# A change to a kernel

A Trainium2 kernel in raw Bass. Each change is traced through the code before it is run; then its result is given, and at the end why.

## The inputs

From the reference program:

~~~python
kernel_name = 'mk_flamingo_gated_d1_seqx_r8_ab13e3'
~~~

The reference program's inputs, by name, type and shape:

~~~text
x: float32 [16, 64, 128]
ctx_1024: float32 [16, 64, 128]
g_xattn: float32 [1]
g_ffn: float32 [1]
L0_xattn_Wk: float32 [128, 128]
L0_xattn_Wv: float32 [128, 128]
L0_xattn_bv: float32 [128]
L0_xattn_Wq: float32 [128, 128]
L0_xattn_bq: float32 [128]
L0_xattn_Wo: float32 [128, 128]
L0_xattn_bo: float32 [128]
L0_ffn_gate_w: float32 [8, 128]
L0_ffn_w1: float32 [512, 8, 128]
L0_ffn_b1: float32 [8, 512]
L0_ffn_w2: float32 [128, 8, 512]
L0_ffn_b2: float32 [8, 128]
~~~

## The kernel

This version passes the check below. Parts that the changes do not touch are left out, as marked.

~~~python
from contextlib import ExitStack
import concourse.bass as bass
from concourse import mybir
ALU = mybir.AluOpType
ACT = mybir.ActivationFunctionType
AX_X = mybir.AxisListType.X
F32, F16, BF16 = mybir.dt.float32, mybir.dt.float16, mybir.dt.bfloat16
I32, U32 = mybir.dt.int32, mybir.dt.uint32
P = 128
# ... lines 10 to 17 stand in the diff
HALVES = 2
SLOT_TILE = HALVES * P
EDGES = TOKENS // SLOT_TILE
REGION = TOKENS + SLOT_TILE
RUNS = P // EXPERTS
PAD_RUN = SLOT_TILE // RUNS
PAD_ROW = EXPERTS * REGION
N_TILES = (SLOTS - EXPERTS) // SLOT_TILE + EXPERTS
AHEAD = 12
ROW = P + 2
TARGET, GATE = P, P + 1
NO_TARGET = 4 * SLOTS
EPS = 1e-5
WSCALE = 16.0
SCORE_SCALE = float(P) ** -0.5
(NORM_T, COPY_NORM_T, QUERIES, COPY_QUERIES, SCORES, MAXIMUM, EXPONENT, PROBS_T, COPY_PROBS_T, ATTEND, RESIDUAL,
 CENTRED_T, COPY_CENTRED_T, ROUTE, CHOOSE, RANKS, FILL, SEND) = range(18)
SKEW = 3
STEPS = SKEW * (GROUPS - 1) + SEND + 1
W1_STEPS, W2_STEPS = [1, 13, 15, 17], [19, 21, 23, 25]
W1_LO_STEPS, W2_LO_STEPS = [], []
WQ, WK, WV, WOT, GATEW, BQ, BV, BO, GX, GF, B1 = 0, P, 2 * P, 3 * P, 4 * P, 4 * P + 8, 4 * P + 9, 4 * P + 10, 5 * P + 10, 5 * P + 11, 5 * P + 12
WCOLS = B1 + EXPERTS * BLOCKS
def gated_block(nc, x, ctx_t, wpack, b2, w1, w2, out):
    ctx = ExitStack()
    with ctx:
        def sb(name, shape, dt):
            return ctx.enter_context(nc.sbuf_tensor(name, shape, dt))
        def sem(name):
            return ctx.enter_context(nc.semaphore(name))
        rows_dram = nc.dram_tensor("dispatched", [PAD_ROW + SLOT_TILE, ROW], I32, kind="Internal").ap()
        results_dram = nc.dram_tensor("results", [SLOTS, P], F32, kind="Internal").ap()
        ident = sb("ident", [P, P], F32)
        ident16 = sb("ident16", [P, P], F16)
        before = sb("before", [P, P], BF16)
        ones = sb("ones", [P, P], BF16)
        iota_i = sb("iota_i", [P, EXPERTS], I32)
        region_i = sb("region_i", [P, EXPERTS], I32)
        region = sb("region", [P, EXPERTS], F32)
        target = sb("target", [P, TILES, TOP_K], I32)
        pad_rows = sb("pad_rows", [P, PAD_RUN, ROW], I32)
        run_sel = sb("run_sel", [P, EXPERTS], F32)
        run_i = sb("run_i", [P, EXPERTS], I32)
# ... lines 61 to 67 left out
        tile_i = sb("tile_i", [1, N_TILES, EXPERTS], I32)
        tile_no = sb("tile_no", [1, N_TILES, EXPERTS], F32)
        edge_i = sb("edge_i", [1, EXPERTS, EDGES], I32)
        edge = sb("edge", [1, EXPERTS, EDGES], F32)
        upto = sb("upto", [1, EXPERTS, EXPERTS], F32)
        x_sb = sb("x_sb", [P, TILES, P], F32)
        ctx_sb = sb("ctx_sb", [P, TOKENS], F32)
        wp = sb("wp", [P, WCOLS], F32)
        b2_in = sb("b2_in", [33, EXPERTS * P], F32)
        w1_sb = sb("w1_sb", [P, EXPERTS, FF], F32)
# ... lines 78 to 82 left out
        b2_hi = sb("b2_hi", [33, EXPERTS * P], F16)
        b2_16 = sb("b2_16", [33, EXPERTS, P], F16)
        fused = sb("fused", [P, 3 * P + 1], F32)
        tanhs = sb("tanhs", [P, 2], F32)
        out_bias = sb("out_bias", [P, P], F32)
        x_bias = sb("x_bias", [P, TILES, P], F32)
        stats = sb("stats", [P, TILES, 6], F32)
        meanvar = sb("meanvar", [P, TILES, 2], F32)
        var_eps = sb("var_eps", [P, TILES], F32)
        rstd = sb("rstd", [P, TILES], F32)
        xn = sb("xn", [P, TILES, P], F32)
# ... lines 94 to 111 stand in the diff
        choice = sb("choice", [P, TILES, TOP_K, EXPERTS], F32)
        chosen = sb("chosen", [P, TILES, EXPERTS], BF16)
        shifted = sb("shifted", [P, TILES, EXPERTS], F32)
        exps = sb("exps", [P, TILES, EXPERTS], F32)
        exp_sum = sb("exp_sum", [P, TILES], F32)
        exp_rec = sb("exp_rec", [P, TILES], F32)
        gate_scale = sb("gate_scale", [P, 1], F32)
        place = sb("place", [P, TILES, EXPERTS], F32)
        place_k = sb("place_k", [P, TILES, TOP_K, EXPERTS], F32)
        slot_f = sb("slot_f", [P, TILES, TOP_K], F32)
        slot = sb("slot", [P, TOP_K * TILES], U32)
        rows = sb("rows", [P, TILES, TOP_K, ROW], I32)
        counts = sb("counts", [1, EXPERTS], F32)
        over = sb("over", [1, EXPERTS, EDGES], F32)
# ... lines 126 to 128 left out
        past = sb("past", [1, N_TILES, EXPERTS], F32)
        past_n = sb("past_n", [1, N_TILES, EXPERTS], F32)
        tile_e = sb("tile_e", [1, N_TILES], F32)
        tile_base = sb("tile_base", [1, N_TILES], F32)
        tile_row = sb("tile_row", [1, N_TILES], F32)
        tile_row2 = sb("tile_row2", [1, N_TILES], F32)
        tile_rows = sb("tile_rows", [1, N_TILES], I32)
        tile_experts = sb("tile_experts", [1, N_TILES], I32)
        in_rows = sb("in_rows", [P, 2, HALVES, ROW], I32)
        xs_t = sb("xs_t", [P, 2, 2, SLOT_TILE], F16)
        hid = sb("hid", [P, 2, BLOCKS, SLOT_TILE], F32)
        hid_hi = sb("hid_hi", [P, 2, BLOCKS, SLOT_TILE], F16)
        hid_lo = sb("hid_lo", [P, 2, BLOCKS, SLOT_TILE], F16)
        y_sb = sb("y_sb", [P, N_TILES, HALVES, P], F32)
        aims = sb("aims", [P, N_TILES, HALVES, 2], I32)
        row_parts, in_parts = rows[:].bitcast(F16), in_rows[:].bitcast(F16)
        res = sb("res", [P, TILES, TOP_K, P], F32)
        out_sb = sb("out_sb", [P, TILES, P], F32)
        bank = [ctx.enter_context(nc.psum_tensor(f"bank{i}", [P, 512], F32)) for i in range(8)]
        once = bank[0]
        v_bank = [bank[1], bank[5]]
        once = bank[0]
        xnt_bank = bank[4]
        q_bank = bank[7]
# ... lines 153 to 166 stand in the diff
        dve = sem("dve")
        var_ok, rstd_ok, xn_ok = sem("var_ok"), sem("rstd_ok"), sem("xn_ok")
        v_ps, v_ok, v_ones = sem("v_ps"), sem("v_ok"), sem("v_ones")
        xnt_ps, xnt_ok, q_ps, q_ok = sem("xnt_ps"), sem("xnt_ok"), sem("q_ps"), sem("q_ok")
        s_ps, sub_ok, prob_ok = sem("s_ps"), sem("sub_ok"), sem("prob_ok")
        pt_ps, pt_ok, o_ps = sem("pt_ps"), sem("pt_ok"), sem("o_ps")
        var2_ok, rstd2_ok, centred_ok = sem("var2_ok"), sem("rstd2_ok"), sem("centred_ok")
        ct_ps, ct_ok, logit_ps = sem("ct_ps"), sem("ct_ok"), sem("logit_ps")
        chosen_ok, rank_ps, shift_ok, exps_ok = sem("chosen_ok"), sem("rank_ps"), sem("shift_ok"), sem("exps_ok")
        hi_ok, row_ok = sem("hi_ok"), sem("row_ok")
        group_done = sem("group_done")
        sent = sem("sent")
        padded, pads_ok, filled = sem("padded"), sem("pads_ok"), sem("filled")
        count_ps, table_ok = sem("count_ps"), sem("table_ok")
        w1hi_ok, w1_ok, w2hi_ok, w2_ok, b2_ok = sem("w1hi_ok"), sem("w1_ok"), sem("w2hi_ok"), sem("w2_ok"), sem("b2_ok")
        loaded = [sem(f"loaded{i}") for i in range(2)]
        xs_in_ps, xs_ok, hid_in_ps, hid_hi_ok, hid_ok, hid_lo_ok = sem("xs_in_ps"), sem("xs_ok"), sem("hid_in_ps"), sem("hid_hi_ok"), sem("hid_ok"), sem("hid_lo_ok")
        y_in_ps, y_ok, row_read = sem("y_in_ps"), sem("y_ok"), sem("row_read")
        scattered = sem("scattered")
        ld_res, out_ok, stored = [sem(f"ld_res{i}") for i in range(4)], sem("out_ok"), sem("stored")
        x_view = x.rearrange("(t p) d -> p t d", p=P)
# ... lines 188 to 207 stand in the diff
            sp.wait_ge(table_ok, 1)
            first = [sp.value_load(tile_rows[0:1, t:t + 1], min_val=0, max_val=PAD_ROW) for t in range(2)]
            sp.wait_ge(sent, 16 * SLOTS // P)
            sp.wait_ge(filled, 16)
            sp.wait_ge(padded, 16)
            def load_rows(at, s):
                sp.dma_start(in_rows[:, s, :, :], rows_dram[bass.ds(at, SLOT_TILE), :].rearrange("(p r) c -> p r c", r=HALVES)).then_inc(loaded[s], 16)
            def next_rows(t, s):
                at = sp.value_load(tile_rows[0:1, bass.ds(t, 1)], min_val=0, max_val=PAD_ROW)
                sp.wait_ge(row_read, t - 1)
                load_rows(at, s)
            load_rows(first[0], 0)
            load_rows(first[1], 1)
            with sp.Fori(1, N_TILES // 2) as k:
                next_rows(2 * k, 0)
                next_rows(2 * k + 1, 1)
            next_rows(N_TILES - 1, 0)
            sp.wait_ge(scattered, 16 * HALVES * N_TILES)
            for i in range(4):
                q = slice(2 * i, 2 * i + 2)
                sp.dma_start(res[:, q, :, :], res_view[:, q, :, :]).then_inc(ld_res[i], 16)
            for i in range(4):
                q = slice(2 * i, 2 * i + 2)
                sp.wait_ge(out_ok, i + 1)
                sp.dma_start(out_view[:, q, :], out_sb[:, q, :]).then_inc(stored, 16)
# ... lines 233 to 239 stand in the diff
                                            rows[:, t, k, :], None).then_inc(sent, 16)
        @block.gpsimd
        def _(pool):
            pool.memset(ident[:], 0.0).then_inc(pool_set, 1)
            pool.memset(minus_half[:], -0.5).then_inc(pool_set, 1)
# ... lines 245 to 256 stand in the diff
                pool.tensor_tensor(rstd[:, h], var_eps[:, h], minus_half[:, h], ALU.pow).then_inc(rstd_ok, 1)
            pool.memset(probs[:], 0.0).then_inc(probs_zero, 1)
            for m in (ident16, out_sel):
                pool.memset(m[:], 0.0).then_inc(pool_set, 1)
# ... lines 261 to 267 stand in the diff
                               pattern=[[1, P]], channel_multiplier=-1).then_inc(pool_set, 1)
            pool.affine_select(out=upto[:], in_=upto[:], compare_op=ALU.is_ge, fill=0.0, base=0,
                               pattern=[[1, EXPERTS], [-1, EXPERTS]], channel_multiplier=0).then_inc(pool_set, 1)
            pool.affine_select(out=run_sel[:], in_=run_sel[:], compare_op=ALU.is_ge, fill=0.0, base=0,
# ... lines 272 to 288 stand in the diff
                pool.tensor_tensor(rstd2[:, group(g)], var_eps2[:, group(g)], minus_half[:, group(g)], ALU.pow).then_inc(rstd2_ok, 1)
            for step in range(STEPS):
                for g in range(GROUPS):
                    stage = step - SKEW * g
                    if stage == CENTRED_T:
                        rstd_of(g)
                    elif stage == SEND:
                        send(pool, g)
            pool.wait_ge(pads_ok, 1)
            pool.indirect_dma_start(rows_dram.rearrange("s (c one) -> (s c) one", one=1),
# ... lines 299 to 301 left out
            for t in range(N_TILES):
# ... lines 303 to 308 left out
        def _(act):
            act.dma_start(wp[:], wpack).then_inc(ld_w, 16)
            act.wait_ge(ld_w, 16)
            act.activation(tanhs[:], wp[:, GX:GF + 1], ACT.Tanh).then_inc(tanh_ok, 1)
            act.wait_ge(fused_ps, 1)
            act.activation(fused[:, 0:P], once[:, 0:P], ACT.Copy)
            act.wait_ge(tanh_ok, 1)
            act.activation(fused[:, P:2 * P], once[:, P:2 * P], ACT.Copy, scale=tanhs[:, 0:1])
            act.activation(fused[:, 2 * P:3 * P + 1], once[:, 2 * P:3 * P + 1], ACT.Copy).then_inc(fused_ok, 1)
            for h in range(2):
# ... lines 319 to 348 stand in the diff
                act.wait_ge(shift_ok, g + 1)
                act.activation(exps[:, group(g), :], shifted[:, group(g), :], ACT.Exp).then_inc(exps_ok, 1)
            def weights_hi(to, at, loaded_all, made, i):
                act.wait_ge(loaded_all, 16)
                q = experts_of(i)
                act.activation(to[:, q], at[:, q], ACT.Copy, scale=WSCALE).then_inc(made, 1)
            act.wait_ge(probs_zero, 1)
            for step in range(STEPS):
                for g in range(GROUPS):
                    stage = step - SKEW * g
# ... lines 359 to 371 left out
                if step in W1_STEPS:
                    weights_hi(w1_hi, w1_sb, ld_w1, w1hi_ok, W1_STEPS.index(step))
                if step in W2_STEPS:
                    weights_hi(w2_hi, w2_sb, ld_w2, w2hi_ok, W2_STEPS.index(step))
            b1 = wp[:, B1:B1 + EXPERTS * BLOCKS].rearrange("p (e b) -> p e b", b=BLOCKS)
            def gelu(t, s, first=False):
# ... lines 378 to 380 left out
                for b in range(BLOCKS):
                    if b % 2 == 0:
                        act.wait_ge(hid_in_ps, 2 * t + b // 2 + 1)
                    psum = hid_ps[s][b // 2][:, b % 2 * SLOT_TILE:(b % 2 + 1) * SLOT_TILE]
                    act.activation(hid[:, s, b, :], psum, ACT.Gelu_apprx_tanh, bias=b1[:, bass.ds(e, 1), b:b + 1],
                                   scale=1.0 / WSCALE).then_inc(hid_ok, 1)
                    if b % 2:
                        act.wait_ge(hid_ok, BLOCKS * t + b + 1)
                        act.activation(hid_hi[:, s, b - 1:b + 1, :], hid[:, s, b - 1:b + 1, :], ACT.Copy).then_inc(hid_hi_ok, 1)
# ... lines 390 to 392 left out
            with act.Fori(1, N_TILES // 2) as k:
                gelu(2 * k, 0)
                gelu(2 * k + 1, 1)
            gelu(N_TILES - 1, 0)
        @block.tensor
        def _(pe):
            pe.wait_ge(ld_w, 16)
            pe.wait_ge(dve_set, 1)
            ps = once
            pe.matmul(ps[:, 0:P], wp[:, WQ:WQ + P], wp[:, WK:WK + P], start=True, stop=True)
            pe.matmul(ps[:, P:2 * P], wp[:, WV:WV + P], wp[:, WOT:WOT + P], start=True, stop=True)
            pe.matmul(ps[:, 2 * P:2 * P + 1], wp[:, WK:WK + P], wp[:, BQ:BQ + 1], start=True, stop=True)
            pe.matmul(ps[:, 2 * P + 1:3 * P + 1], out_bias[:], wp[:, WOT:WOT + P], start=True, stop=True).then_inc(fused_ps, 1)
            def values(h):
                if h == 0:
                    pe.wait_ge(ld_ctx, 16)
                for j in range(HALF):
                    t = h * HALF + j
                    mm = pe.matmul(v_bank[h][:, j * P:(j + 1) * P], ctx_sb[:, t * P:(t + 1) * P], fused[:, P:2 * P],
# ... lines 412 to 436 stand in the diff
                mm.then_inc(s_ps, 1)
            def probs_t(g):
# ... lines 439 to 476 stand in the diff
                        mm = pe.matmul(turn[g % 2][:, at:at + EXPERTS], ones[:], chosen[:, u, :], start=False, stop=u == t - 1)
                mm.then_inc(rank_ps, 1)
            pe.wait_ge(fused_ok, 1)
            for h in range(2):
                values(h)
            pe.wait_ge(ident_ok, 1)
            for step in range(STEPS):
                for g in range(GROUPS):
                    stage = step - SKEW * g
                    if stage == NORM_T:
# ... lines 487 to 501 left out
            for t in range(TILES):
                mm = pe.matmul(xnt_bank[:, COUNT:COUNT + EXPERTS], ones[:], chosen[:, t, :],
                               start=t == 0, stop=t == TILES - 1)
            mm.then_inc(count_ps, 1)
            def expert_of(t):
                return pe.value_load(tile_experts[0:1, t:t + 1], min_val=0, max_val=EXPERTS - 1)
            def turn_rows(t):
# ... lines 509 to 515 left out
                for r in range(HALVES):
                    mm = pe.transpose(to[:, SLOT_TILE + r * P:SLOT_TILE + (r + 1) * P], in_parts[:, s, r, P:2 * P], ident16[:])
                mm.then_inc(xs_in_ps, 1)
            def hidden(t, e):
# ... lines 520 to 524 left out
                for b in range(BLOCKS):
                    to = hid_ps[s][b // 2][:, b % 2 * SLOT_TILE:(b % 2 + 1) * SLOT_TILE]
                    pe.matmul(to, w1_hi[:, bass.ds(e, 1), b * P:(b + 1) * P], hi, start=True, stop=False)
                    pe.matmul(to, w1_hi[:, bass.ds(e, 1), b * P:(b + 1) * P], lo, start=False, stop=False)
                    mm = pe.matmul(to, w1_lo[:, bass.ds(e, 1), b * P:(b + 1) * P], hi, start=False, stop=True)
                    if b % 2:
                        mm.then_inc(hid_in_ps, 1)
            def output(t, e):
# ... lines 533 to 536 left out
                for r in range(HALVES):
                    pe.matmul(y_ps[r][:, 0:P], out_sel[:], b2_16[:, bass.ds(e, 1), :], start=True, stop=False)
# ... lines 539 to 541 left out
                                  start=False, stop=False)
                for b in range(BLOCKS):
                    if b % 2 == 0:
                        pe.wait_ge(hid_lo_ok, 2 * t + b // 2 + 1)
                    for r in range(HALVES):
                        pe.matmul(y_ps[r][:, 0:P], hid_hi[:, s, b, r * P:(r + 1) * P], w2_hi[:, bass.ds(e, 1), b * P:(b + 1) * P],
                                  start=False, stop=False)
                        mm = pe.matmul(y_ps[r][:, 0:P], hid_lo[:, s, b, r * P:(r + 1) * P], w2_hi[:, bass.ds(e, 1), b * P:(b + 1) * P],
                                       start=False, stop=b == BLOCKS - 1)
                mm.then_inc(y_in_ps, 1)
# ... lines 552 to 559 stand in the diff
                if t + 1 < N_TILES:
                    turn_rows(t + 1)
                hidden(t, experts[t])
                if len(experts) < N_TILES:
                    experts.append(expert_of(len(experts)))
                if t:
                    output(t - 1, experts[t - 1])
            output(N_TILES - 1, experts[N_TILES - 1])
        @block.vector
        def _(v):
            done = 0
            def then(instruction):
                nonlocal done
                instruction.then_inc(dve, 1)
                done += 1
                return done
            v.memset(b2_in[:], 0.0).then_inc(zeroed, 1)
            v.memset(ones[:], 1.0)
            v.memset(v_sb[:, :, P:P + 1], 1.0).then_inc(v_ones, 1)
            then(v.memset(b2_16[:], 0.0))
            v.wait_ge(ld_w, 16)
            v.tensor_copy(out_bias[:], wp[:, BV:BV + 1].to_broadcast((P, P))).then_inc(dve_set, 1)
            for i in range(2):
# ... lines 583 to 589 left out
                v.wait_ge(dve, n)
                h = slice(i * HALF, (i + 1) * HALF)
                v.tensor_scalar(var_eps[:, h], meanvar[:, h, 1], EPS, None, ALU.add).then_inc(var_ok, 1)
            for t in range(TILES):
                v.wait_ge(rstd_ok, t // HALF + 1)
                v.tensor_scalar(xn[:, t, :], x_sb[:, t, :], meanvar[:, t, 0:1], rstd[:, t:t + 1],
                                ALU.subtract, ALU.mult).then_inc(xn_ok, 1)
            v.wait_ge(fused_ok, 1)
            n = then(v.tensor_tensor(out_bias[:], fused[:, 2 * P + 1:3 * P + 1], wp[:, BO:BO + P], ALU.add))
            v.wait_ge(dve, n)
# ... lines 600 to 660 stand in the diff
            def fill_rows_of(g):
                v.wait_ge(exps_ok, g + 1)
                n = then(v.tensor_reduce(exp_sum[:, group(g)], exps[:, group(g), :], AX_X, ALU.add))
                v.wait_ge(dve, n)
# ... lines 665 to 681 stand in the diff
                v.wait_ge(hi_made, i + 1)
                v.scalar_tensor_tensor(to[:, q, :], at[:, q, :], WSCALE, hi[:, q, :], ALU.mult, ALU.subtract).then_inc(made_lo, 1)
            v.wait_ge(dve, made)
            for step in range(STEPS):
                for g in range(GROUPS):
                    stage = step - SKEW * g
                    if stage == MAXIMUM:
                        score_max(g)
                    elif stage == RESIDUAL:
# ... lines 691 to 697 left out
                if step in W1_LO_STEPS:
                    weights_lo(w1_lo, w1_sb, w1_hi, w1hi_ok, w1_ok, W1_LO_STEPS.index(step))
                if step in W2_LO_STEPS:
                    weights_lo(w2_lo, w2_sb, w2_hi, w2hi_ok, w2_ok, W2_LO_STEPS.index(step))
            v.wait_ge(count_ps, 1)
            then(v.tensor_copy(counts[:], xnt_bank[0:1, COUNT:COUNT + EXPERTS]))
            n = then(v.tensor_tensor(run_row[:], xnt_bank[:, COUNT:COUNT + EXPERTS], run_from[:], ALU.add))
            v.wait_ge(dve, n)
            then(v.tensor_tensor(run_word[:], run_row[:], run_sel[:], ALU.mult))
            n = then(v.tensor_tensor(over[:], counts[:, :, None].to_broadcast((1, EXPERTS, EDGES)), edge[:], ALU.is_gt))
            v.wait_ge(dve, n)
            then(v.tensor_reduce(pad_at[:], run_word[:], AX_X, ALU.add))
            n = then(v.tensor_reduce(n_tiles[:], over[:], AX_X, ALU.add))
            v.wait_ge(dve, n)
            v.tensor_copy(pad_slot[:], pad_at[:]).then_inc(pads_ok, 1)
            n = then(v.tensor_tensor(upto_n[:], upto[:], n_tiles[:, None, :].to_broadcast((1, EXPERTS, EXPERTS)), ALU.mult))
            v.wait_ge(dve, n)
            n = then(v.tensor_reduce(ends[:], upto_n[:], AX_X, ALU.add))
            v.wait_ge(dve, n)
            n = then(v.tensor_tensor(past[:], tile_no[:], ends[:, None, :].to_broadcast((1, N_TILES, EXPERTS)), ALU.is_ge))
            v.wait_ge(dve, n)
            then(v.tensor_reduce(tile_e[:], past[:], AX_X, ALU.add))
            n = then(v.tensor_tensor(past_n[:], past[:], n_tiles[:, None, :].to_broadcast((1, N_TILES, EXPERTS)), ALU.mult))
            v.wait_ge(dve, n)
            n = then(v.tensor_reduce(tile_base[:], past_n[:], AX_X, ALU.add))
            v.wait_ge(dve, n)
            then(v.tensor_scalar(tile_experts[:], tile_e[:], float(EXPERTS - 1), None, ALU.min))
            n = then(v.tensor_tensor(tile_row[:], tile_no[:, :, 0], tile_base[:], ALU.subtract))
            v.wait_ge(dve, n)
            n = then(v.tensor_scalar(tile_row2[:], tile_e[:], float(REGION // SLOT_TILE), None, ALU.mult))
            v.wait_ge(dve, n)
# ... lines 729 to 744 stand in the diff
                    v.wait_ge(hid_in_ps, t - 1)
                v.tensor_copy(xs_t[:, s, :, :], xs_ps[s][:, :].bitcast(F16)[:, 0:2 * SLOT_TILE].rearrange("p (c s) -> p c s", c=2)).then_inc(xs_ok, 1)
                v.tensor_copy(aims[:, t, :, :], in_rows[:, s, :, TARGET:GATE + 1]).then_inc(row_read, 1)
            def low_part(t, s, first=False):
                if not first:
                    v.wait_ge(y_in_ps, t - 1)
                for i in range(2):
                    v.wait_ge(hid_hi_ok, 2 * t + i + 1)
                    b = slice(2 * i, 2 * i + 2)
                    v.tensor_tensor(hid_lo[:, s, b, :], hid[:, s, b, :], hid_hi[:, s, b, :], ALU.subtract).then_inc(hid_lo_ok, 1)
            def gated(t, s):
                v.wait_ge(y_in_ps, t + 1)
                v.wait_ge(row_read, t + 1)
                for r in range(HALVES):
                    m = v.tensor_scalar(y_sb[:, t, r, :], y_ps[r][:, 0:P], aims[:].bitcast(F32)[:, t, r, 1:2], None, ALU.mult)
# ... lines 760 to 762 left out
            for t in range(N_TILES):
                low_part(t, t % 2, t < 2)
                if t + 2 < N_TILES:
                    copy_rows(t + 2, t % 2)
                gated(t, t % 2)
            for i in range(4):
                q = slice(2 * i, 2 * i + 2)
                v.wait_ge(ld_res[i], 16)
                n = then(v.tensor_tensor(out_sb[:, q, :], x1[:, q, :], res[:, q, 0, :], ALU.add))
                v.wait_ge(dve, n)
                v.tensor_tensor(out_sb[:, q, :], out_sb[:, q, :], res[:, q, 1, :], ALU.add).then_inc(out_ok, 1)
def kernel(**inputs):
# ... lines 775 to 783 left out
    arrays = {
        "x": a["x"].reshape(TOKENS, P),
        "ctx_t": a["ctx_1024"].reshape(TOKENS, P).T,
        "wpack": np.concatenate(wide, axis=1),
        "b2": a["L0_ffn_b2"].reshape(1, EXPERTS * P),
        "w1": a["L0_ffn_w1"].transpose(2, 1, 0),
# ... lines 790 to 795 left out
    out = nc.dram_tensor("out", (TOKENS, P), F32, kind="ExternalOutput").ap()
    gated_block(nc, *args, out)
    result = run_bass_kernel_spmd(nc, [arrays], core_ids=[0])
    return result.results[0]["out"].reshape(BATCH, SEQ, P)
~~~

## The check

Each version is built for the chip and then run in the instruction-level simulator with its race detector on. The run must end, and the outputs must be finite and agree with the reference within bounds. A version can fail by a data race, a semaphore race, a deadlock, NaN or inf, wrong values, a read of memory that it has not written, or a refusal by the build. The simulator fills memory that was never written with NaN and refuses most reads of bytes that still belong to an earlier tile.

## Change 1, to the kernel above

~~~diff
--- before.py
+++ after.py
@@ -10,8 +10,10 @@
 BATCH, SEQ = 16, 64
 TOKENS = BATCH * SEQ
 TILES = TOKENS // P
-GROUP = 2
-GROUPS = TILES // GROUP
+SIZES = [3, 3, 2]
+GROUPS = len(SIZES)
+STARTS = [sum(SIZES[:g]) for g in range(GROUPS + 1)]
+PARTS = 4
 EXPERTS, TOP_K, FF = 8, 2, 512
 BLOCKS = FF // P
 SLOTS = TOP_K * TOKENS
@@ -94,18 +96,18 @@
         xn_t = sb("xn_t", [P, TOKENS], F32)
         q_t = sb("q_t", [P, TOKENS], F32)
         v_sb = sb("v_sb", [P, TILES, P + 1], F32)
-        s_max = sb("s_max", [P, GROUPS, GROUP], F32)
-        s_sub = sb("s_sub", [P, GROUPS, GROUP, SEQ], F32)
+        s_max = sb("s_max", [P, TILES], F32)
+        s_sub = sb("s_sub", [P, TILES, SEQ], F32)
         probs = sb("probs", [P, TILES, P], F32)
-        p_t = sb("p_t", [P, GROUPS, GROUP * P], F32)
-        rden = sb("rden", [P, GROUPS, GROUP], F32)
+        p_t = sb("p_t", [P, TOKENS], F32)
+        rden = sb("rden", [P, TILES], F32)
         x1 = sb("x1", [P, TILES, P], F32)
         stats2 = sb("stats2", [P, TILES, 6], F32)
         meanvar2 = sb("meanvar2", [P, TILES, 2], F32)
         var_eps2 = sb("var_eps2", [P, TILES], F32)
         rstd2 = sb("rstd2", [P, TILES], F32)
         centred = sb("centred", [P, TILES, P], F32)
-        centred_t = sb("centred_t", [P, GROUPS, GROUP * P], F32)
+        centred_t = sb("centred_t", [P, TOKENS], F32)
         logits = sb("logits", [P, TILES, EXPERTS], F32)
         sorted_l = sb("sorted_l", [P, TILES, EXPERTS], F32)
         index = sb("index", [P, TILES, EXPERTS], U32)
@@ -153,14 +155,15 @@
         turn = [bank[1], bank[5]]
         probs_bank = [bank[2], bank[6]]
         score = [bank[3], bank[0]]
-        LOGIT, RANK, COUNT = 408, 432, 0
+        LOGIT = max(SIZES) * P
+        RANK, COUNT = LOGIT + max(SIZES) * EXPERTS, 0
         xs_ps = [bank[0], bank[4]]
         hid_ps = [[bank[1], bank[3]], [bank[5], bank[7]]]
         y_ps = [bank[2], bank[6]]
         ld_x, ld_ctx, ld_w = [sem(f"ld_x{i}") for i in range(2)], sem("ld_ctx"), sem("ld_w")
         ld_b, ld_w1, ld_w2 = sem("ld_b"), sem("ld_w1"), sem("ld_w2")
         pool_set, ident_ok, probs_zero, consts = sem("pool_set"), sem("ident_ok"), sem("probs_zero"), sem("consts")
-        dve_set, pads_set = sem("dve_set"), sem("pads_set")
+        dve_set, pads_set, iotas = sem("dve_set"), sem("pads_set"), sem("iotas")
         zeroed = sem("zeroed")
         fused_ps, fused_ok, tanh_ok = sem("fused_ps"), sem("fused_ok"), sem("tanh_ok")
         bias_ok, xbias_ok = sem("bias_ok"), sem("xbias_ok")
@@ -188,20 +191,24 @@
         out_view = out.rearrange("(t p) d -> p t d", p=P)
         res_view = results_dram.rearrange("(t k p) d -> p t k d", p=P, k=TOP_K)
         HALF = TILES // 2
-        def experts_of(g):
-            return slice(g * EXPERTS // GROUPS, (g + 1) * EXPERTS // GROUPS)
+        def experts_of(i):
+            return slice(i * EXPERTS // PARTS, (i + 1) * EXPERTS // PARTS)
         def group(g):
-            return slice(g * GROUP, (g + 1) * GROUP)
+            return slice(STARTS[g], STARTS[g + 1])
+        def tiles_of(g):
+            return range(STARTS[g], STARTS[g + 1])
+        def tokens(g):
+            return slice(STARTS[g] * P, STARTS[g + 1] * P)
         block = ctx.enter_context(nc.Block())
         @block.sync
         def _(sp):
             for i in range(2):
                 sp.dma_start(x_sb[:, i * HALF:(i + 1) * HALF, :], x_view[:, i * HALF:(i + 1) * HALF, :]).then_inc(ld_x[i], 16)
             sp.dma_start(ctx_sb[:], ctx_t).then_inc(ld_ctx, 16)
-            sp.dma_start(w1_sb[:], w1).then_inc(ld_w1, 16)
             sp.wait_ge(zeroed, 1)
             for i in range(2):
                 sp.dma_start(b2_in[32 * i:32 * i + 1, :], b2).then_inc(ld_b, 16)
+            sp.dma_start(w1_sb[:], w1).then_inc(ld_w1, 16)
             sp.dma_start(w2_sb[:], w2).then_inc(ld_w2, 16)
             sp.wait_ge(pads_set, 1)
             sp.dma_start(rows_dram[PAD_ROW:PAD_ROW + SLOT_TILE, :].rearrange("(p r) c -> p r c", r=HALVES), pad_rows[:, 0:HALVES, :]).then_inc(padded, 16)
@@ -233,7 +240,7 @@
             sp.wait_ge(stored, 64)
         def send(pool, g):
             pool.wait_ge(row_ok, g + 1)
-            for t in range(g * GROUP, (g + 1) * GROUP):
+            for t in tiles_of(g):
                 for k in range(TOP_K):
                     j = TOP_K * t + k
                     pool.indirect_dma_start(rows_dram, bass.IndirectOffsetOnAxis(ap=slot[:, j:j + 1], axis=0),
@@ -245,12 +252,12 @@
             pool.wait_ge(pool_set, 2)
             pool.affine_select(out=ident[:], in_=ident[:], compare_op=ALU.not_equal, fill=1.0, base=0,
                                pattern=[[-1, P]], channel_multiplier=1).then_inc(ident_ok, 1)
-            pool.iota(iota_i[:], [[1, EXPERTS]], base=0, channel_multiplier=0).then_inc(pool_set, 1)
-            pool.iota(region_i[:], [[REGION, EXPERTS]], base=0, channel_multiplier=0).then_inc(pool_set, 1)
-            pool.iota(target[:], [[TOP_K * P, TILES], [P, TOP_K]], base=0, channel_multiplier=1).then_inc(pool_set, 1)
-            pool.iota(tile_i[:], [[1, N_TILES], [0, EXPERTS]], base=0, channel_multiplier=0).then_inc(pool_set, 1)
-            pool.iota(run_i[:], [[REGION - SLOT_TILE, EXPERTS]], base=0, channel_multiplier=PAD_RUN).then_inc(pool_set, 1)
-            pool.iota(edge_i[:], [[0, EXPERTS], [SLOT_TILE, EDGES]], base=0, channel_multiplier=0).then_inc(pool_set, 1)
+            pool.iota(iota_i[:], [[1, EXPERTS]], base=0, channel_multiplier=0).then_inc(iotas, 1)
+            pool.iota(region_i[:], [[REGION, EXPERTS]], base=0, channel_multiplier=0).then_inc(iotas, 1)
+            pool.iota(target[:], [[TOP_K * P, TILES], [P, TOP_K]], base=0, channel_multiplier=1).then_inc(iotas, 1)
+            pool.iota(tile_i[:], [[1, N_TILES], [0, EXPERTS]], base=0, channel_multiplier=0).then_inc(iotas, 1)
+            pool.iota(run_i[:], [[REGION - SLOT_TILE, EXPERTS]], base=0, channel_multiplier=PAD_RUN).then_inc(iotas, 1)
+            pool.iota(edge_i[:], [[0, EXPERTS], [SLOT_TILE, EDGES]], base=0, channel_multiplier=0).then_inc(iotas, 1)
             for i in range(2):
                 h = slice(i * HALF, (i + 1) * HALF)
                 pool.wait_ge(var_ok, i + 1)
@@ -261,7 +268,7 @@
             pool.memset(before[:], 1.0).then_inc(pool_set, 1)
             pool.memset(upto[:], 1.0).then_inc(pool_set, 1)
             pool.memset(run_sel[:], float(ROW)).then_inc(pool_set, 1)
-            pool.wait_ge(pool_set, 13)
+            pool.wait_ge(pool_set, 7)
             pool.affine_select(out=ident16[:], in_=ident16[:], compare_op=ALU.not_equal, fill=1.0, base=0,
                                pattern=[[-1, P]], channel_multiplier=1).then_inc(pool_set, 1)
             pool.affine_select(out=before[:], in_=before[:], compare_op=ALU.is_gt, fill=0.0, base=0,
@@ -272,17 +279,17 @@
                                pattern=[[-RUNS, EXPERTS]], channel_multiplier=1).then_inc(pool_set, 1)
             for i in range(2):
                 if i:
-                    pool.wait_ge(pool_set, 18)
+                    pool.wait_ge(pool_set, 12)
                 pool.affine_select(out=out_sel[:], in_=out_sel[:], compare_op=ALU.not_equal, fill=1.0,
                                    base=-32 * i, pattern=[[0, P]], channel_multiplier=1).then_inc(pool_set, 1)
             pool.affine_select(out=run_sel[:], in_=run_sel[:], compare_op=ALU.is_ge, fill=0.0, base=RUNS - 1,
                                pattern=[[RUNS, EXPERTS]], channel_multiplier=-1).then_inc(pool_set, 1)
-            pool.wait_ge(pool_set, 20)
+            pool.wait_ge(pool_set, 14)
             pool.engine_nop().then_inc(consts, 1)
             pool.wait_ge(bias_ok, 1)
             pool.tensor_tensor(x_bias[:], x_sb[:], out_bias[:, None, :].to_broadcast((P, TILES, P)), ALU.add).then_inc(xbias_ok, 1)
             pool.memset(pad_rows[:], 0).then_inc(pool_set, 1)
-            pool.wait_ge(pool_set, 21)
+            pool.wait_ge(pool_set, 15)
             pool.memset(pad_rows[:, :, TARGET:TARGET + 1], NO_TARGET).then_inc(pads_set, 1)
             def rstd_of(g):
                 pool.wait_ge(var2_ok, g + 1)
@@ -319,30 +326,28 @@
                 act.wait_ge(v_ps, h + 1)
                 act.activation(v_sb[:, h * HALF:(h + 1) * HALF, 0:P], v_bank[h][:, :].rearrange("p (t d) -> p t d", d=P),
                                ACT.Copy).then_inc(v_ok, 1)
-            def tokens(g):
-                return slice(g * GROUP * P, (g + 1) * GROUP * P)
             def copy_nt(g):
                 act.wait_ge(xnt_ps, g + 1)
-                act.activation(xn_t[:, tokens(g)], xnt_bank[:, 0:GROUP * P], ACT.Copy).then_inc(xnt_ok, 1)
+                act.activation(xn_t[:, tokens(g)], xnt_bank[:, 0:SIZES[g] * P], ACT.Copy).then_inc(xnt_ok, 1)
             def copy_q(g):
                 act.wait_ge(q_ps, g + 1)
-                act.activation(q_t[:, tokens(g)], q_bank[:, 0:GROUP * P], ACT.Identity,
+                act.activation(q_t[:, tokens(g)], q_bank[:, 0:SIZES[g] * P], ACT.Identity,
                                bias=fused[:, 2 * P:2 * P + 1]).then_inc(q_ok, 1)
             def exp_scores(g):
                 act.wait_ge(sub_ok, g + 1)
                 for h in range(2):
                     half = slice(h * SEQ, (h + 1) * SEQ)
-                    act.activation(probs[half, group(g), half], s_sub[half, g, :, :], ACT.Exp,
+                    act.activation(probs[half, group(g), half], s_sub[half, group(g), :], ACT.Exp,
                                    scale=SCORE_SCALE).then_inc(prob_ok, 1)
             def copy_pt(g):
                 act.wait_ge(pt_ps, g + 1)
-                act.activation(p_t[:, g, :], probs_bank[g % 2][:, 0:GROUP * P], ACT.Copy).then_inc(pt_ok, 1)
+                act.activation(p_t[:, tokens(g)], probs_bank[g % 2][:, 0:SIZES[g] * P], ACT.Copy).then_inc(pt_ok, 1)
             def copy_ct(g):
                 act.wait_ge(ct_ps, g + 1)
-                act.activation(centred_t[:, g, :], turn[g % 2][:, 0:GROUP * P], ACT.Copy).then_inc(ct_ok, 1)
+                act.activation(centred_t[:, tokens(g)], turn[g % 2][:, 0:SIZES[g] * P], ACT.Copy).then_inc(ct_ok, 1)
             def high_part(g):
                 act.wait_ge(rstd2_ok, g + 1)
-                for t in range(g * GROUP, (g + 1) * GROUP):
+                for t in tiles_of(g):
                     act.activation(row_parts[:, t, :, 0:P], centred[:, t, None, :].to_broadcast((P, TOP_K, P)), ACT.Copy,
                                    scale=rstd2[:, t:t + 1]).then_inc(hi_ok, 1)
             def exp_logits(g):
@@ -412,25 +417,25 @@
                                    start=True, stop=True)
                 mm.then_inc(v_ps, 1)
             def norm_t(g):
-                pe.wait_ge(xn_ok, (g + 1) * GROUP)
+                pe.wait_ge(xn_ok, STARTS[g + 1])
                 if g:
                     pe.wait_ge(xnt_ok, g)
-                for j in range(GROUP):
-                    mm = pe.transpose(xnt_bank[:, j * P:(j + 1) * P], xn[:, g * GROUP + j, :], ident[:])
+                for j in range(SIZES[g]):
+                    mm = pe.transpose(xnt_bank[:, j * P:(j + 1) * P], xn[:, STARTS[g] + j, :], ident[:])
                 mm.then_inc(xnt_ps, 1)
             def queries(g):
                 pe.wait_ge(xnt_ok, g + 1)
                 if g:
                     pe.wait_ge(q_ok, g)
-                pe.matmul(q_bank[:, 0:GROUP * P], fused[:, 0:P], xn_t[:, g * GROUP * P:(g + 1) * GROUP * P],
+                pe.matmul(q_bank[:, 0:SIZES[g] * P], fused[:, 0:P], xn_t[:, tokens(g)],
                           start=True, stop=True).then_inc(q_ps, 1)
             def scores(g):
                 pe.wait_ge(q_ok, g + 1)
                 if g >= 2:
                     pe.wait_ge(var2_ok, g - 1)
-                for j in range(GROUP):
+                for j in range(SIZES[g]):
                     for h in range(2):
-                        at = (g * GROUP + j) * P + h * SEQ
+                        at = (STARTS[g] + j) * P + h * SEQ
                         mm = pe.matmul(score[g % 2][h * SEQ:(h + 1) * SEQ, j * SEQ:(j + 1) * SEQ],
                                        q_t[:, at:at + SEQ], ctx_sb[:, at:at + SEQ],
                                        start=True, stop=True)
@@ -439,38 +444,38 @@
                 pe.wait_ge(prob_ok, 2 * (g + 1))
                 if g >= 2:
                     pe.wait_ge(pt_ok, g - 1)
-                for j in range(GROUP):
-                    mm = pe.transpose(probs_bank[g % 2][:, j * P:(j + 1) * P], probs[:, g * GROUP + j, :], ident[:])
+                for j in range(SIZES[g]):
+                    mm = pe.transpose(probs_bank[g % 2][:, j * P:(j + 1) * P], probs[:, STARTS[g] + j, :], ident[:])
                 mm.then_inc(pt_ps, 1)
             def attend(g):
                 pe.wait_ge(pt_ok, g + 1)
                 if g == 0:
                     pe.wait_ge(v_ok, 2)
                     pe.wait_ge(v_ones, 1)
-                for j in range(GROUP):
-                    mm = pe.matmul(score[g % 2][:, j * (P + 1):(j + 1) * (P + 1)], p_t[:, g, j * P:(j + 1) * P],
-                                   v_sb[:, g * GROUP + j, :], start=True, stop=True)
+                for j in range(SIZES[g]):
+                    mm = pe.matmul(score[g % 2][:, j * (P + 1):(j + 1) * (P + 1)], p_t[:, (STARTS[g] + j) * P:(STARTS[g] + j + 1) * P],
+                                   v_sb[:, STARTS[g] + j, :], start=True, stop=True)
                 mm.then_inc(o_ps, 1)
             def centred_turn(g):
                 pe.wait_ge(centred_ok, g + 1)
                 if g >= 2:
                     pe.wait_ge(group_done, g - 1)
-                for j in range(GROUP):
-                    mm = pe.transpose(turn[g % 2][:, j * P:(j + 1) * P], centred[:, g * GROUP + j, :], ident[:])
+                for j in range(SIZES[g]):
+                    mm = pe.transpose(turn[g % 2][:, j * P:(j + 1) * P], centred[:, STARTS[g] + j, :], ident[:])
                 mm.then_inc(ct_ps, 1)
             def route(g):
                 pe.wait_ge(ct_ok, g + 1)
-                for j in range(GROUP):
+                for j in range(SIZES[g]):
                     at = LOGIT + j * EXPERTS
-                    mm = pe.matmul(turn[g % 2][:, at:at + EXPERTS], centred_t[:, g, j * P:(j + 1) * P],
+                    mm = pe.matmul(turn[g % 2][:, at:at + EXPERTS], centred_t[:, (STARTS[g] + j) * P:(STARTS[g] + j + 1) * P],
                                    wp[:, GATEW:GATEW + EXPERTS], start=True, stop=True)
                 mm.then_inc(logit_ps, 1)
             def ranks(g):
                 pe.wait_ge(chosen_ok, g + 1)
                 if g == 0:
                     pe.wait_ge(consts, 1)
-                for j in range(GROUP):
-                    t = g * GROUP + j
+                for j in range(SIZES[g]):
+                    t = STARTS[g] + j
                     at = RANK + j * EXPERTS
                     mm = pe.matmul(turn[g % 2][:, at:at + EXPERTS], before[:], chosen[:, t, :], start=True, stop=t == 0)
                     for u in range(t):
@@ -552,8 +557,8 @@
             pe.wait_ge(row_ok, GROUPS)
             pe.wait_ge(table_ok, 1)
             experts = [expert_of(t) for t in range(AHEAD)]
-            pe.wait_ge(w1_ok, GROUPS)
-            pe.wait_ge(w2_ok, GROUPS)
+            pe.wait_ge(w1_ok, PARTS)
+            pe.wait_ge(w2_ok, PARTS)
             pe.wait_ge(b2_ok, 1)
             turn_rows(0)
             for t in range(N_TILES):
@@ -600,61 +605,67 @@
             v.wait_ge(tanh_ok, 1)
             then(v.tensor_scalar(gate_scale[:], tanhs[:, 1:2], 1.0 / WSCALE, None, ALU.mult))
             v.tensor_scalar(out_bias[:], out_bias[:], tanhs[:, 0:1], None, ALU.mult).then_inc(bias_ok, 1)
-            v.wait_ge(consts, 1)
+            v.wait_ge(ld_b, 32)
+            n = then(v.tensor_scalar(b2_hi[:], b2_in[:], WSCALE, None, ALU.mult))
+            v.wait_ge(dve, n)
+            parts = b2_16[:].rearrange("p e f -> p (e f)")
+            v.scalar_tensor_tensor(parts[32:33, :], b2_in[32:33, :], WSCALE, b2_hi[32:33, :], ALU.mult, ALU.subtract)
+            v.tensor_copy(parts[0:1, :], b2_hi[0:1, :]).then_inc(b2_ok, 1)
+            v.wait_ge(iotas, 6)
             then(v.tensor_copy(region[:], region_i[:]))
             then(v.tensor_copy(tile_no[:], tile_i[:]))
             then(v.tensor_copy(edge[:], edge_i[:]))
             then(v.tensor_copy(run_from[:], run_i[:]))
             made = then(v.tensor_copy(rows[:, :, :, TARGET], target[:]))
             def score_max(g):
-                s = score[g % 2][:, 0:GROUP * SEQ].rearrange("p (j s) -> p j s", j=GROUP)
+                s = score[g % 2][:, 0:SIZES[g] * SEQ].rearrange("p (j s) -> p j s", j=SIZES[g])
                 v.wait_ge(s_ps, g + 1)
-                n = then(v.tensor_reduce(s_max[:, g, :], s, AX_X, ALU.max))
-                v.wait_ge(dve, n)
-                v.tensor_tensor(s_sub[:, g, :, :], s, s_max[:, g, :, None].to_broadcast((P, GROUP, SEQ)),
+                n = then(v.tensor_reduce(s_max[:, group(g)], s, AX_X, ALU.max))
+                v.wait_ge(dve, n)
+                v.tensor_tensor(s_sub[:, group(g), :], s, s_max[:, group(g), None].to_broadcast((P, SIZES[g], SEQ)),
                                 ALU.subtract).then_inc(sub_ok, 1)
             def residual(g):
-                attended = score[g % 2][:, 0:GROUP * (P + 1)].rearrange("p (j c) -> p j c", j=GROUP)
+                attended = score[g % 2][:, 0:SIZES[g] * (P + 1)].rearrange("p (j c) -> p j c", j=SIZES[g])
                 v.wait_ge(o_ps, g + 1)
-                n = then(v.reciprocal(rden[:, g, :], attended[:, :, P]))
+                n = then(v.reciprocal(rden[:, group(g)], attended[:, :, P]))
                 v.wait_ge(dve, n)
                 v.wait_ge(xbias_ok, 1)
-                for j in range(GROUP):
-                    t = g * GROUP + j
-                    n = then(v.scalar_tensor_tensor(x1[:, t, :], attended[:, j, 0:P], rden[:, g, j:j + 1],
+                for j in range(SIZES[g]):
+                    t = STARTS[g] + j
+                    n = then(v.scalar_tensor_tensor(x1[:, t, :], attended[:, j, 0:P], rden[:, t:t + 1],
                                                     x_bias[:, t, :], ALU.mult, ALU.add))
                 v.wait_ge(dve, n)
-                for t in range(g * GROUP, (g + 1) * GROUP):
+                for t in tiles_of(g):
                     n = then(v.bn_stats(stats2[:, t, :], x1[:, t, :]))
                 v.wait_ge(dve, n)
-                for t in range(g * GROUP, (g + 1) * GROUP):
+                for t in tiles_of(g):
                     n = then(v.bn_aggr(meanvar2[:, t, :], stats2[:, t, :]))
                 v.wait_ge(dve, n)
                 v.tensor_scalar(var_eps2[:, group(g)], meanvar2[:, group(g), 1], EPS, None, ALU.add).then_inc(var2_ok, 1)
-                for t in range(g * GROUP, (g + 1) * GROUP):
+                for t in tiles_of(g):
                     m = v.tensor_scalar(centred[:, t, :], x1[:, t, :], meanvar2[:, t, 0:1], None, ALU.subtract)
                 m.then_inc(centred_ok, 1)
             def choose(g):
                 v.wait_ge(logit_ps, g + 1)
                 v.wait_ge(rstd2_ok, g + 1)
-                n = then(v.tensor_tensor(logits[:, group(g), :], turn[g % 2][:, LOGIT:LOGIT + GROUP * EXPERTS].rearrange(
-                    "p (j e) -> p j e", j=GROUP), rstd2[:, group(g), None].to_broadcast((P, GROUP, EXPERTS)), ALU.mult))
-                v.wait_ge(dve, n)
-                for t in range(g * GROUP, (g + 1) * GROUP):
+                n = then(v.tensor_tensor(logits[:, group(g), :], turn[g % 2][:, LOGIT:LOGIT + SIZES[g] * EXPERTS].rearrange(
+                    "p (j e) -> p j e", j=SIZES[g]), rstd2[:, group(g), None].to_broadcast((P, SIZES[g], EXPERTS)), ALU.mult))
+                v.wait_ge(dve, n)
+                for t in tiles_of(g):
                     n = then(v.max(sorted_l[:, t, :], logits[:, t, :]))
                 v.wait_ge(dve, n)
-                for t in range(g * GROUP, (g + 1) * GROUP):
+                for t in tiles_of(g):
                     n = then(v.max_index(index[:, t, :], sorted_l[:, t, :], logits[:, t, :]))
                 v.tensor_tensor(shifted[:, group(g), :], sorted_l[:, group(g), :],
-                                sorted_l[:, group(g), 0:1].to_broadcast((P, GROUP, EXPERTS)), ALU.subtract).then_inc(shift_ok, 1)
-                v.wait_ge(dve, n)
-                n = then(v.tensor_tensor(choice[:, group(g), :, :], iota_i[:, None, None, :].to_broadcast((P, GROUP, TOP_K, EXPERTS)),
-                                         index[:, group(g), 0:TOP_K, None].to_broadcast((P, GROUP, TOP_K, EXPERTS)), ALU.is_equal))
+                                sorted_l[:, group(g), 0:1].to_broadcast((P, SIZES[g], EXPERTS)), ALU.subtract).then_inc(shift_ok, 1)
+                v.wait_ge(dve, n)
+                n = then(v.tensor_tensor(choice[:, group(g), :, :], iota_i[:, None, None, :].to_broadcast((P, SIZES[g], TOP_K, EXPERTS)),
+                                         index[:, group(g), 0:TOP_K, None].to_broadcast((P, SIZES[g], TOP_K, EXPERTS)), ALU.is_equal))
                 v.wait_ge(dve, n)
                 v.tensor_tensor(chosen[:, group(g), :], choice[:, group(g), 0, :], choice[:, group(g), 1, :],
                                 ALU.add).then_inc(chosen_ok, 1)
             def low_parts(g):
-                for t in range(g * GROUP, (g + 1) * GROUP):
+                for t in tiles_of(g):
                     v.wait_ge(hi_ok, t + 1)
                     then(v.scalar_tensor_tensor(row_parts[:, t, :, P:2 * P], centred[:, t, None, :].to_broadcast((P, TOP_K, P)),
                                                 rstd2[:, t:t + 1], row_parts[:, t, :, 0:P], ALU.mult, ALU.subtract))
@@ -665,17 +676,17 @@
                 n = then(v.reciprocal(exp_rec[:, group(g)], exp_sum[:, group(g)]))
                 v.wait_ge(dve, n)
                 then(v.scalar_tensor_tensor(rows[:].bitcast(F32)[:, group(g), :, GATE], exps[:, group(g), 0:TOP_K], gate_scale[:, 0:1],
-                                            exp_rec[:, group(g), None].to_broadcast((P, GROUP, TOP_K)), ALU.mult, ALU.mult))
+                                            exp_rec[:, group(g), None].to_broadcast((P, SIZES[g], TOP_K)), ALU.mult, ALU.mult))
                 v.wait_ge(rank_ps, g + 1)
-                v.tensor_tensor(place[:, group(g), :], turn[g % 2][:, RANK:RANK + GROUP * EXPERTS].rearrange("p (j e) -> p j e", j=GROUP),
-                                region[:, None, :].to_broadcast((P, GROUP, EXPERTS)), ALU.add).then_inc(group_done, 1)
+                v.tensor_tensor(place[:, group(g), :], turn[g % 2][:, RANK:RANK + SIZES[g] * EXPERTS].rearrange("p (j e) -> p j e", j=SIZES[g]),
+                                region[:, None, :].to_broadcast((P, SIZES[g], EXPERTS)), ALU.add).then_inc(group_done, 1)
                 v.wait_ge(group_done, g + 1)
                 n = then(v.tensor_tensor(place_k[:, group(g), :, :], choice[:, group(g), :, :],
-                                         place[:, group(g), None, :].to_broadcast((P, GROUP, TOP_K, EXPERTS)), ALU.mult))
+                                         place[:, group(g), None, :].to_broadcast((P, SIZES[g], TOP_K, EXPERTS)), ALU.mult))
                 v.wait_ge(dve, n)
                 n = then(v.tensor_reduce(slot_f[:, group(g), :], place_k[:, group(g), :, :], AX_X, ALU.add))
                 v.wait_ge(dve, n)
-                v.tensor_copy(slot[:, TOP_K * g * GROUP:TOP_K * (g + 1) * GROUP],
+                v.tensor_copy(slot[:, TOP_K * STARTS[g]:TOP_K * STARTS[g + 1]],
                               slot_f[:, group(g), :].rearrange("p t k -> p (t k)")).then_inc(row_ok, 1)
             def weights_lo(to, at, hi, hi_made, made_lo, i):
                 q = experts_of(i)
@@ -729,16 +740,10 @@
             n = then(v.tensor_tensor(tile_base[:], tile_row[:], tile_row2[:], ALU.add))
             v.wait_ge(dve, n)
             v.tensor_scalar(tile_rows[:], tile_base[:], float(SLOT_TILE), float(PAD_ROW), ALU.mult, ALU.min).then_inc(table_ok, 1)
-            for i in range(len(W1_LO_STEPS), GROUPS):
+            for i in range(len(W1_LO_STEPS), PARTS):
                 weights_lo(w1_lo, w1_sb, w1_hi, w1hi_ok, w1_ok, i)
-            for i in range(len(W2_LO_STEPS), GROUPS):
+            for i in range(len(W2_LO_STEPS), PARTS):
                 weights_lo(w2_lo, w2_sb, w2_hi, w2hi_ok, w2_ok, i)
-            v.wait_ge(ld_b, 32)
-            n = then(v.tensor_scalar(b2_hi[:], b2_in[:], WSCALE, None, ALU.mult))
-            v.wait_ge(dve, n)
-            parts = b2_16[:].rearrange("p e f -> p (e f)")
-            v.scalar_tensor_tensor(parts[32:33, :], b2_in[32:33, :], WSCALE, b2_hi[32:33, :], ALU.mult, ALU.subtract)
-            v.tensor_copy(parts[0:1, :], b2_hi[0:1, :]).then_inc(b2_ok, 1)
             def copy_rows(t, s, first=False):
                 v.wait_ge(xs_in_ps, t + 1)
                 if not first:
~~~

### Trace

1. The diff in order.
- Constants: `GROUP = 2` and `GROUPS = TILES // GROUP` (4) become `SIZES = [3, 3, 2]`, `GROUPS` = 3, `STARTS` = [0, 3, 6, 8], `PARTS = 4`.
- SBUF: `s_max`, `s_sub`, `p_t`, `rden`, `centred_t` are reshaped to flat tile or token indexing.
- PSUM columns: `LOGIT` and `RANK` are computed. Semaphore `iotas` is new.
- Helpers: `experts_of` uses `PARTS`; `tiles_of` and `tokens` are new.
- Sync: the `w1_sb` load moves behind the two `b2_in` loads.
- Pool: `send` loops over `tiles_of`; six iotas increment `iotas`; waits on `pool_set` drop by 6.
- Scalar: copies use `SIZES[g] * P` columns.
- Tensor: group loops use `SIZES` and `STARTS`; waits on `w1_ok` and `w2_ok` use `PARTS`.
- Vector: the b2 split moves ahead of the step loop; `consts` becomes `iotas` at 6; group views change; the tail `weights_lo` loops end at `PARTS`.

2. Do the wider groups fit their banks? `LOGIT` = 384, `RANK` = 384 + 24 = 408, and ranks end at column 432. Turned tiles take columns 0 to 383. Attended output takes 3 * 129 = 387 columns, scores 192, and queries 384. All are below the 512 fp32 of one bank, so every single matmul stays in one bank. Closed.

3. Do reshaped buffers keep their size? `p_t` and `centred_t` were 4 * 256 = 1024 elements and are `TOKENS` = 1024. `s_sub` was 4 * 2 * 64 and is 8 * 64. No growth, and each group writes the slice that it later reads.

4. Are the `pool_set` counts right? The first two memsets give 2. `ident16` and `out_sel` give 4; `before`, `upto` and `run_sel` give 7, so the wait at 7 covers them. Four selects give 11, the first `out_sel` select 12, which the wait at 12 needs. The second gives 13, `run_sel` 14, and `pool.wait_ge(pool_set, 14)` follows. `pad_rows` gives 15. Each wait equals all increments issued before it, so none can be met by a different increment. Closed.

5. Vector no longer waits on `consts` itself, yet later reads `run_sel` and `upto`. Who orders these? `ranks(0)` has `pe.wait_ge(consts, 1)` before its matmuls, which lead to `then_inc(rank_ps, 1)`. `fill_rows_of` has `v.wait_ge(rank_ps, g + 1)` before the tail of Vector reads them. The chain pool, PE, Vector closes it. The iota outputs copied early (`region_i`, `tile_i`, `edge_i`, `run_i`, `target`) and `iota_i` have `v.wait_ge(iotas, 6)`, with exactly six increments.

6. The moved b2 block: `v.wait_ge(ld_b, 32)` needs both DMAs at 16 each. They follow `sp.wait_ge(zeroed, 1)`, incremented by Vector's first memset, so no cycle arises. `b2_16` was zeroed by a `then(...)` instruction; `v.wait_ge(dve, n)` after `b2_hi` covers that earlier tick and the `b2_hi` write. The two writes into `parts` hit rows 32 and 0, which are disjoint. Closed.

7. Group trips. `norm_t` waits on `xn_ok` at 3, 6, 8; Vector increments once per tile, total 8. For g=2, `scores` reuses bank 3 with `var2_ok` at 1, from `residual(0)` after its last PSUM reads. `centred_turn(2)` reuses bank 1 with `group_done` at 1, given by the `place` read in group 0's fill. `probs_t(2)` waits on `pt_ok` at 1. `hi_ok` counts tiles, 8 in total. `send` issues 8 * 2 = 16 DMAs, giving 256 = 16 * SLOTS // P. All are met.

8. Step order for those reuses: `scores(2)` stands at PE step 6 + 4 = 10. `residual(0)` stands at Vector step 10 and needs `o_ps` from PE step 9. `centred_turn(2)` is PE step 17 and fill of group 0 is step 16. No cycle there.

9. What else depends on `GROUPS`? `STEPS = SKEW * (GROUPS - 1) + SEND + 1`. The 18 names number `SEND` as 17. Before: 3 * 3 + 17 + 1 = 27, steps 0 to 26. After: 3 * 2 + 17 + 1 = 24, steps 0 to 23. The lists are unchanged: `W1_STEPS, W2_STEPS = [1, 13, 15, 17], [19, 21, 23, 25]`.

10. Does step 25 still run? In the Scalar loop, `if step in W2_STEPS: weights_hi(w2_hi, w2_sb, ld_w2, w2hi_ok, W2_STEPS.index(step))` fires at 19, 21 and 23, the last trip. Index 3 at step 25 is never emitted. All four w1 parts are emitted (1, 13, 15, 17), so `w1hi_ok` reaches 4, but `w2hi_ok` ends at 3. The old loop, reaching 26, emitted all four, so the passing code had no use for another emitter; the unprinted lines 359 to 371 and 390 to 392 are unchanged.

11. Who waits for the fourth? `W2_LO_STEPS` is empty, so the tail runs `for i in range(len(W2_LO_STEPS), PARTS)`, i = 0 to 3. At i = 3, `v.wait_ge(hi_made, i + 1)` asks `w2hi_ok` for 4 and sees 3. Vector stops, and `w2_ok` stays at 3. PE stops at `pe.wait_ge(w2_ok, PARTS)`, before `turn_rows(0)` and `hidden`. Scalar leaves its loop and waits in `gelu` for `hid_in_ps`, which only PE's `hidden` increments. Sync waits for `scattered`, behind results that never come. None can advance.

12. Could something else fail sooner? Everything in the attention and routing part up to the w2 split is ordered by steps 4 to 8, and `w2_hi` for experts 6 and 7 is never read because Vector and PE are stopped first. The missing increment is independent of schedule. The forecast is a hang: Vector waits for ever on `w2hi_ok` reaching 4, because shortening the pipeline to 24 steps dropped the weight part placed at step 25.

Verdict before the run: it deadlocks (chance of passing: 2 in 100).

### Result

The version deadlocked.

~~~text
DeadlockException: Deadlock detected!
simulate(): machine quiescent with 12 timeline(s) still parked — deadlock:
  The program has branches, so an instruction said to be still to come may never run.
  Core 0: DVE is stuck at I-2811 (TensorScalarPtr, kernel.py:694): w2hi_ok (Sem158) is 3 and must be >= 4. Everything found on this core that adds to it has run; ACT I-406 (Activation, kernel.py:359) is the last in program order.
  Core 0: ACT is stuck at I-3048 (FusedRegOps, just before kernel.py:390): hid_in_ps (Sem165) is 0 and must be >= 1. PE I-978 (Matmult, kernel.py:534) would add 1, but comes 18 instructions after I-946, where PE is stuck; 29 more instructions would add to it.
  Core 0: SP is stuck at I-3041 (FusedRegOps, just before kernel.py:221): row_read (Sem171) is 0 and must be >= 1. DVE I-2814 (TensorCopy, kernel.py:752) would add 1, but comes 2 instructions after I-2811, whe
~~~

## Trying a fix

Steps 9 to 11 found it. DVE's I-2811 has `w2hi_ok` at 3, needing 4, and the message says every adder has run: the entry 25 lies outside the 24 trips. ACT and SP wait downstream. `W1_STEPS` fits; a repair must put four distinct steps below 24.

~~~diff
--- before.py
+++ after.py
@@ -37,5 +37,5 @@
 SKEW = 3
 STEPS = SKEW * (GROUPS - 1) + SEND + 1
-W1_STEPS, W2_STEPS = [1, 13, 15, 17], [19, 21, 23, 25]
+W1_STEPS, W2_STEPS = [1, 13, 15, 17], [19, 21, 22, 23]
 W1_LO_STEPS, W2_LO_STEPS = [], []
 WQ, WK, WV, WOT, GATEW, BQ, BV, BO, GX, GF, B1 = 0, P, 2 * P, 3 * P, 4 * P, 4 * P + 8, 4 * P + 9, 4 * P + 10, 5 * P + 10, 5 * P + 11, 5 * P + 12
~~~

Steps 19, 21, 22 and 23 all lie in 0 to 23, so Scalar emits four parts in index order and `w2hi_ok` reaches 4. Vector then raises `w2_ok` to 4 and PE goes on. The new copy waits only on `ld_w2`, which nothing later holds back, and adds no buffer. The remaining risk is the expert loop, which the hang hid; its printed counts and banks are unchanged, so that risk is small. Chance of passing: 92 in 100.

The patched version passed the check.

The pass confirms that four parts emitted inside 24 steps end the hang and that the expert loop then runs; the patched version was not run on a chip. The patch cures the fault and gives up the two-step spacing of the last w2 parts. "a repair must put four distinct steps below 24" is too strong: emitting the missing part after Scalar's step loop would also supply the increment.

## Why change 1 failed

The rule comes from the code and the message: a step listed at or beyond `STEPS` emits nothing, while the wait still counts it. Before the change, four groups gave 27 steps, which protected the entry 25. A chip would hang too: the increment is absent from the program, and the Trainium skill's page "Debugging Trainium Hangs" names unsatisfiable semaphore waits as a usual cause.

The trace in hindsight. The forecast was right. Steps 9 and 10 decided it, and step 11 found the wait. One statement in step 11 is false: "Sync waits for `scattered`". SP stops earlier, in `next_rows` at `sp.wait_ge(row_read, t - 1)`. For t = 2 this needs 1, and the message shows `row_read` at 0. Step 1 also calls the helper `tokens` new, but the diff moves it out of Scalar's block and rewrites it with `STARTS`; the forecast does not rest on that. Step 10 leans on left-out lines being unchanged; the message supports it, and the pass of the patched version bears out that the list of steps was the fault.

To carry over. When a change shortens an unrolled schedule, compare every list of step numbers with the new last step, and count the increments still emitted against the final waits that expect all of them.
